# A change to a kernel

A Trainium2 kernel in raw Bass. Each change is traced through the code before it is run; then its result is given, and at the end why.

## The inputs

The reference program's inputs, by name, type and shape:

~~~text
L0_attn_x: float32 [8, 512, 128]
L0_attn_wq: float32 [128, 128]
L0_attn_bq: float32 [128]
L0_attn_wk: float32 [128, 128]
L0_attn_bk: float32 [128]
L0_attn_wv: float32 [128, 128]
L0_attn_bv: float32 [128]
L0_attn_wp: float32 [128, 128]
L0_attn_bp: float32 [128]
L0_ffn_weight: float32 [128, 128]
L0_ffn_bias: float32 [128]
~~~

## The kernel

This version passes the check below. Parts that the changes do not touch are left out, as marked.

~~~python
from contextlib import ExitStack
import numpy as np
import concourse.bass as bass
from concourse import mybir
F32 = mybir.dt.float32
F32R = mybir.dt.float32r
BF16 = mybir.dt.bfloat16
U32 = mybir.dt.uint32
ALU = mybir.AluOpType
ACT = mybir.ActivationFunctionType
X = mybir.AxisListType.X
P = 128
# ... lines 13 to 16 left out
N_HEAD = 16
# ... lines 18 to 21 left out
def build_layer(nc, x, xT_in, proj_wT, ffn_w, bias_cols, bias_rows, tables, out):
    B, T, C = x.shape
    H, D = N_HEAD, C // N_HEAD
    NT = T // P
    NP = H // 2
    NG = H // 4
    SLOTS = 10
    NB = C // BLOCK
    VW = 32
    assert C == P and D == 8 and NT == 4 and NG == 4 and B % 2 == 0
    q_dram = nc.dram_tensor("q_parts", (3, D, 2 * NP, T), BF16).ap()
    k_dram = nc.dram_tensor("k_parts", (3, D, 2 * NP, T), BF16).ap()
    with ExitStack() as ctx:
        def sb(name, shape, dt=F32):
            return ctx.enter_context(nc.sbuf_tensor(name, shape, dt))
        def ps(name, shape):
            return ctx.enter_context(nc.psum_tensor(name, shape, F32))
        def sem(name):
            return ctx.enter_context(nc.semaphore(name))
        tab = sb("tab", [P, 2 * T + 2 * P])
        cos, sin = tab[:, 0:T], tab[:, T:2 * T]
        ident = tab[:, 2 * T:2 * T + P]
        causal = tab[:, 2 * T + P:2 * T + 2 * P]
        ident_bf = sb("ident_bf", [P, P], BF16)
# ... lines 46 to 55 stand in the diff
        xT = [sb(f"xT{i}", [P, T]) for i in range(2)]
        rot_a = sb("rot_a", [P, 2, T])
        rot_b = sb("rot_b", [P, 2, T])
        part = sb("part", [P, 2, 3, T], BF16)
        qs = [sb(f"qs{i}", [P, NP, T], BF16) for i in range(2)]
        ks = [sb(f"ks{i}", [P, NP, 2, T], BF16) for i in range(2)]
        val = [sb(f"val{i}", [P, NT, H, VW]) for i in range(2)]
        rowmax = sb("rowmax", [P, 2, 2, 2, 2, 2 * NT, 2])
# ... lines 64 to 68 left out
        rden = sb("rden", [P, NT, 4])
        y_tok = sb("y_tok", [P, NT, H, D])
        backT = sb("backT", [P, T])
        x_res = sb("x_res", [P, NT, P])
        stats = sb("stats", [P, 2, NT, 6])
        mv = sb("mv", [P, 2, NT, 2])
        vpe = sb("vpe", [P, 2, NT])
        rstd = sb("rstd", [P, 2, NT])
        nmr = sb("nmr", [P, 2, NT])
        x1 = sb("x1", [P, NT, P])
        x1_bias = sb("x1_bias", [P, NT, P])
        fw_t = x1_bias[:, :, :].rearrange("p a (n c) -> p a n c", c=BLOCK)
        amax = sb("amax", [P, NT * NB])
        mxs = sb("mxs", [P, NT * NB])
        mxi = sb("mxi", [P, NT * NB])
        xq = sb("xq", [P, NT * NB, BLOCK])
        mag = sb("mag", [P, 2, NT * NB, BLOCK])
        rnd = sb("rnd", [P, 2, NT * NB, BLOCK])
        x2 = sb("x2", [P, NT, P])
        max_ps = [ps(f"max_ps{i}", [P, T]) for i in range(3)]
        exp_ps = [ps(f"exp_ps{i}", [P, T]) for i in range(2)]
        val_ps = ps("val_ps", [P, T])
        misc_ps = [ps(f"misc{i}", [P, T]) for i in range(2)]
# ... lines 92 to 105 left out
        constants_set = sem("constants_set")
# ... lines 107 to 121 left out
        max_split = sem("max_split")
        exp_full = sem("exp_full")
        exp_done = sem("exp_done")
        masked = sem("masked")
        val_full = sem("val_full")
        y_copied = sem("y_copied")
        rden_set = sem("rden_set")
        xb_done = sem("xb_done")
        st1_done = sem("st1_done")
        mv1_done = sem("mv1_done")
        vpe1_done = sem("vpe1_done")
        rstd1_done = sem("rstd1_done")
        nmr1_done = sem("nmr1_done")
        x1_done = sem("x1_done")
# ... lines 136 to 148 left out
        mv2_done = sem("mv2_done")
        vpe2_done = sem("vpe2_done")
        rstd2_done = sem("rstd2_done")
        nmr2_done = sem("nmr2_done")
# ... lines 153 to 156 left out
        EXP_SCALE = float(np.float32(1.0 / np.sqrt(D)))
# ... lines 158 to 165 left out
            return 16 * 8 * f - 16 * 2 * 2
        MISC = [((0, 1), "linear"), ((0, 3), "max"), ((0, 5), "q"), ((0, 7), "v"), ((0, 9), "y"),
                ((1, 1), "y_back"), ((1, 3), "max"), ((1, 5), "project"), ((1, 7), "k"), ((1, 9), "y"),
                ((2, 4), "max"), ((2, 9), "y"), ((3, 3), "max"), ((3, 8), "xd"), ((3, 9), "y")]
# ... lines 170 to 177 stand in the diff
                   "k_rest": (2, 6), "k_lo": (3, 2), "add_even": (2, 7), "add_odd": (2, 9), "sub_even": (2, 9),
                   "sub_odd": (2, 9), "dequantize": (3, 4), "bias2": (3, 6)}
        VALUES_AT = {0: [0], 2: [1], 6: [3, 2]}
        FRONT = ["q", "k"]
# ... lines 182 to 186 left out
        def misc_order(b):
            first, last = is_at(b, 0), is_at(b, B - 1)
            order = []
            for (g, k), what in MISC:
                if what in FRONT and not has_front(b) or last and (what in ("v", "xd") or what == "max" and g == NG - 1):
                    continue
                if what == "linear" and is_at(b, 1):
                    continue
                if first and (what in BACK or what == "y" and g == 0):
                    if what == "y_back":
                        order.append(((g, k), "weights"))
                    continue
                order.append(((g, k), what))
            return order
        def place(what, g=None):
            return [at for at, w in MISC if w == what and g in (None, at[0])][0]
        class Use:
            def __init__(self, at, before):
                self.bank, self.ps = at % 2, misc_ps[at % 2]
                self.before = at // 2 + before[at % 2]
                self.full, self.free = misc_full[self.bank], misc_free[self.bank]
            def filled(self, eng):
                eng.wait_ge(self.full, self.before + 1)
            def emptied(self, eng):
                eng.wait_ge(self.free, self.before + 1)
# ... lines 212 to 218 stand in the diff
        def misc_use(b, what, g=None):
            at = [place_at for place_at, _ in misc_order(b)].index(place(what, g))
            return Use(at, uses_before(b))
        TAIL = {what: Use(i, uses_before(B))
                for i, what in enumerate(["xd_before", "y", "linear_before", "y_back", "project", "xd", "linear"])}
# ... lines 224 to 229 left out
        def load_x(sp, f, par, use):
            use.filled(sp)
            sp.dma_start(xT[par][:, :], xT_in[f]).then_inc(x_loaded, 16)
        def send_max_rows(sp, b, g, use, par):
            use.emptied(sp)
# ... lines 235 to 238 left out
        def load_residual(sp, b):
            if not (is_at(b, 0)):
                sp.wait_ge(mv1_done, b)
            sp.dma_start(x_res[:, :, :], x_tiles[b]).then_inc(res_loaded, 16)
        def write_parts(sp, f, which):
            dram = (q_dram, k_dram)[which]
            ready = 2 * f + 1 + which
            if not is_at(f, 0):
                sp.wait_ge((q_stacked, k_stacked)[which], stacked_before(which, f))
            sp.wait_ge(lo_done, ready)
# ... lines 249 to 251 left out
        def stack(sp, f, par, which):
            arrived = PARTS_OUT[which] * (f + 1)
            if is_at(f, 0, 1):
                sp.wait_ge(cleared_stacks, 3 * (f + 1))
            elif which == 0:
                sp.wait_ge(exp_full, NG * SLOTS * (f - 1))
            sp.wait_ge(parts_out[which], arrived)
            done = (q_stacked, k_stacked)[which]
            if is_at(f, 0):
                stack_pairs(sp, par, which, 0, 2, first_stacked)
                stack_pairs(sp, par, which, 2, NP, done)
            else:
                stack_pairs(sp, par, which, 0, NP, done)
            if which == 0 and not is_at(f, 0, 1):
                for s in range(2):
                    m = 64 * s + ROW
                    sp.dma_start(qs[par][m:m + 2, :, :], ks[par][m + 2:m + 4, :, s, :]).then_inc(done, 16)
        def stack_pairs(sp, par, which, lo, hi, done):
            dram = (q_dram, k_dram)[which]
            for s in range(2):
                for at, first, n in BLOCKS[which]:
# ... lines 273 to 275 left out
                    sp.dma_start(to, src).then_inc(done, 16)
# ... lines 277 to 290 left out
        def _(sp):
            sp.dma_start(xT[0][:, :], xT_in[0]).then_inc(first_in, 16)
            sp.dma_start(wT[:, :, :], proj_wT).then_inc(first_in, 16)
# ... lines 294 to 297 left out
            stack(sp, 0, 0, 0)
            load_x(sp, 2, 0, BEFORE["v"])
            write_parts(sp, 1, 0)
            write_parts(sp, 1, 1)
            send_max_rows(sp, 0, 0, BEFORE["max"], 0)
            stack_ones(sp, 1)
            def body(b, par):
                if has_front(b) and not is_at(b, 0):
                    load_x(sp, b + 2, par, misc_use(b - 1, "v"))
                if not is_at(b, B - 1):
                    stack(sp, b + 1, 1 - par, 0)
                send_max_rows(sp, b, 1, misc_use(b, "max", 0), par)
                if not is_at(b, 0):
                    load_residual(sp, b - 1)
                if not is_at(b, B - 1):
                    stack(sp, b + 1, 1 - par, 1)
                send_max_rows(sp, b, 2, misc_use(b, "max", 1), par)
# ... lines 315 to 318 left out
                send_max_rows(sp, b, 3, misc_use(b, "max", 2), par)
                if has_front(b):
                    write_parts(sp, b + 2, 1)
                if not is_at(b, B - 1):
                    send_max_rows(sp, b + 1, 0, misc_use(b, "max", 3), 1 - par)
# ... lines 324 to 330 left out
        def rotate_sin(eng, f, which):
            eng.wait_ge(swapped, 2 * f + 1 + which)
            eng.tensor_tensor(rot_b[:, which, :], rot_b[:, which, :], sin, ALU.mult).then_inc(sine_done, 1)
        def rotate_sum(eng, f, which, use):
            use.emptied(eng)
            eng.wait_ge(sine_done, 2 * f + 1 + which)
            eng.tensor_tensor(rot_a[:, which, :], rot_a[:, which, :], rot_b[:, which, :], ALU.add)\
# ... lines 338 to 346 left out
        def over_scales(eng, b):
            eng.wait_ge(mxi_done, b + 1)
            inv = mxi[:, :].rearrange("p (n a) -> p n a", a=1).broadcast_to([P, NT * NB, BLOCK])
            eng.tensor_tensor(xq[:, :, :], x1[:, :, :].rearrange("p i (n c) -> p (i n) c", c=BLOCK), inv,
                            ALU.mult).then_inc(xq_done, 1)
        def dequantize(eng, b):
            eng.wait_ge(min_done, b + 1)
            s = mxs[:, :].rearrange("p (n a) -> p n a", a=1).broadcast_to([P, NT * NB, BLOCK])
            eng.tensor_tensor(rnd[:, 1, :, :], rnd[:, 0, :, :], s, ALU.mult).then_inc(xd_done, 1)
        @block.tensor
        def _(pe):
            def transposes(use, src):
                use.take(pe)
                for i in range(NT):
                    last = nc.tensor.transpose(use.ps[:, i * P:(i + 1) * P], src(i), ident)
                last.then_inc(use.full, 1)
            def project_front(f, use, w, par):
                if not is_at(f, 0):
                    pe.wait_ge(x_loaded, 16 * f)
                use.take(pe)
                nc.tensor.matmul(use.ps[:, :], wT[:, w, :], xT[par][:, :], start=True, stop=True)\
                    .then_inc(use.full, 1)
            def token_rows(use, source, weights):
                use.take(pe)
                for i in range(NT):
                    last = nc.tensor.matmul(use.ps[:, i * P:(i + 1) * P], source[:, i * P:(i + 1) * P],
                                            weights, start=True, stop=True)
                last.then_inc(use.full, 1)
            def score_unit(b, g, u, par):
                n = SLOTS * NG * b + SLOTS * g + u
# ... lines 377 to 404 left out
            def softmax_bank(b, g, k, par):
                n = NG * SLOTS * b + SLOTS * g + k
                if k == 0:
                    pe.wait_ge(maxrow_in, 32 * (NG * b + g + 1))
# ... lines 409 to 422 left out
            def value_part(b, g, j, par):
                n = NG * b + g
# ... lines 425 to 427 left out
                for c in range(4):
# ... lines 429 to 436 left out
                    last = nc.tensor.matmul(val_ps[32 * c:32 * c + VW, j * P:T],
                                            val[par][:, j, 4 * g + c, :], pr, start=j == 0, stop=j == 2,
                                            skip_group_check=True)
                if j == 2:
                    last.then_inc(val_full, 1)
            def turn_max(b, g, use):
                pe.wait_ge(max_split, NG * b + g + 1)
                use.take(pe)
                nc.tensor.matmul(use.ps[0:32, 0:P],
                                 rowmax_bf[:, g % 2, 1, :, :, :, 3].rearrange("p s a m -> p (s a m)"),
                                 ident_bf[:, :], start=True, stop=True).then_inc(use.full, 1)
            def turn_y(b, g, use):
                pe.wait_ge(y_copied, NG * b + g + 1)
                transposes(use, lambda i: y_raw[:, g % 2, i * P:(i + 1) * P])
            def turn_y_back(use, last_y):
                last_y.emptied(pe)
                transposes(use, lambda i: y_tok[:, i, :, :].rearrange("p h d -> p (h d)"))
            def project_out(use, turned):
                turned.emptied(pe)
                token_rows(use, backT, wT[:, WO, :])
            def turn_xd(b, use):
                pe.wait_ge(xd_done, b + 1)
                transposes(use, lambda i: rnd[:, 1, NB * i:NB * (i + 1), :].rearrange("p n c -> p (n c)"))
# ... lines 460 to 465 stand in the diff
                nc.tensor.transpose(use.ps[:, 0:P], fw_t[:, 3, :, :].rearrange("p n c -> p (n c)"),
                                    ident).then_inc(use.full, 1)
            pe.wait_ge(first_in, 16 * N_FIRST)
            project_front(0, BEFORE["q0"], WQ, 0)
            project_front(0, BEFORE["k0"], WK, 0)
            token_rows(BEFORE["v"], xT[0], wT[:, WV, :])
            project_front(1, BEFORE["q1"], WQ, 1)
            project_front(1, BEFORE["k1"], WK, 1)
            pe.wait_ge(masks_cast, 3)
            pe.wait_ge(ones_in[0], 16 * 2)
# ... lines 476 to 481 stand in the diff
                first = is_at(b, 0)
                order = dict(misc_order(b))
                for g in range(NG):
                    for k in range(SLOTS):
# ... lines 486 to 490 left out
                        if k in VALUES_AT and not (first and g == 0):
                            for j in VALUES_AT[k]:
                                if g == 0:
                                    value_part(b - 1, NG - 1, j, 1 - par)
                                else:
                                    value_part(b, g - 1, j, par)
                        what = order.get((g, k))
                        if what == "max":
                            turn_max(*((b, g + 1) if g < NG - 1 else (b + 1, 0)), misc_use(b, what, g))
                        if what == "y":
                            turn_y(*((b, g - 1) if g > 0 else (b - 1, NG - 1)), misc_use(b, what, g))
                        if what == "v":
                            token_rows(misc_use(b, "v"), xT[1 - par], wT[:, WV, :])
                        if what in ("q", "k"):
                            project_front(b + 2, misc_use(b, what), WQ if what == "q" else WK, par)
                        if what == "weights":
                            turn_weights(misc_use(b, "y_back"))
                        if what == "y_back":
                            turn_y_back(misc_use(b, "y_back"), misc_use(b, "y", 0))
                        if what == "project":
                            project_out(misc_use(b, "project"), misc_use(b, "y_back"))
                        if what == "xd":
                            turn_xd(b - 1, misc_use(b, "xd"))
                        if what == "linear":
                            linear(misc_use(b, "linear"), misc_use(b - 1, "xd"))
            for b in range(B):
                body(b, b % 2)
            for j in (0, 1, 3, 2):
                value_part(B - 1, NG - 1, j, 1)
            turn_xd(B - 2, TAIL["xd_before"])
            turn_y(B - 1, NG - 1, TAIL["y"])
# ... lines 522 to 527 left out
        def _(act):
            def copy_misc(use, dst, width=T):
                use.filled(act)
                nc.scalar.activation(dst, use.ps[:, 0:width], ACT.Copy).then_inc(use.free, 1)
            def swap(f, use, which, halves=(0, 1)):
                if 0 in halves:
                    use.filled(act)
                    if not is_at(f, 0):
                        act.wait_ge(parts_out[which], PARTS_OUT[which] * f)
                for h in halves:
                    to, at = 64 * h, 64 - 64 * h
                    last = nc.scalar.activation(rot_b[to:to + 64, which, :], use.ps[at:at + 64, :],
                                                ACT.Identity, bias=bcol[at:at + 64, which:which + 1])
                if 1 in halves:
                    last.then_inc(swapped, 1)
            def split_hi(f, which):
                act.wait_ge(rotated, 2 * f + 1 + which)
                nc.scalar.activation(part[:, which, 0, :], rot_a[:, which, :], ACT.Copy).then_inc(hi_done, 1)
            def split_mid(f, which):
                act.wait_ge(rest_done, 2 * f + 1 + which)
                nc.scalar.activation(part[:, which, 1, :], rot_b[:, which, :], ACT.Copy).then_inc(mid_done, 1)
            def max_rows(b, g, use):
                n = NG * b + g
                use.filled(act)
                if not (is_at(b, 0) and g == 0):
                    act.wait_ge(maxrow_in, 32 * n)
                nc.scalar.activation(maxrow[:, g % 2, :], use.ps[0:32, 0:P], ACT.Copy).then_inc(use.free, 1)
            def exponentials(b, g, k):
                n = NG * SLOTS * b + SLOTS * g + k
                act.wait_ge(exp_full, n + 1)
                if k == 0 and not (is_at(b, 0) and g < 2):
                    act.wait_ge(val_full, NG * b + g - 1)
                nc.scalar.activation(prob[g % 2][:, k, :], exp_ps[k % 2][:, :], ACT.Exp,
                                     scale=EXP_SCALE).then_inc(exp_done, 1)
            def copy_y(b, g):
# ... lines 563 to 568 stand in the diff
                    one = nc.scalar.activation(h[:, i, :], h[:, i, :], ACT.Identity,
                                               bias=nmr[:, which, i:i + 1], scale=rstd[:, which, i:i + 1])
                if last:
                    one.then_inc(done, 1)
            act.dma_start(tab[:, 2 * T:], tables[:, 2 * T:]).then_inc(first_in, 16)
            act.dma_start(bcol[:, :], bias_cols).then_inc(first_in, 16)
            act.dma_start(brow[:, :, :], bias_rows).then_inc(const_in, 16)
            act.dma_start(fw[:, :, :], ffn_w.rearrange("o (n c) -> o n c", c=BLOCK)).then_inc(const_in, 16)
            swap(0, BEFORE["q0"], 0)
            swap(0, BEFORE["k0"], 1)
            split_hi(0, 0)
            split_hi(0, 1)
# ... lines 581 to 586 stand in the diff
            split_hi(1, 0)
            split_hi(1, 1)
            split_mid(1, 0)
            split_mid(1, 1)
            max_rows(0, 0, BEFORE["max"])
            def body(b, par):
                order = dict(misc_order(b))
                for g in range(NG):
                    for k in range(SLOTS):
                        exponentials(b, g, k)
                        if order.get((g, k)) == "max":
                            if g < NG - 1:
                                max_rows(b, g + 1, misc_use(b, "max", g))
                            else:
# ... lines 601 to 606 stand in the diff
                                    swap(b + 2, misc_use(b, "q"), 0, (h,))
                                if (g, k) == ACT_AT["k_swap"][h]:
                                    swap(b + 2, misc_use(b, "k"), 1, (h,))
                            if (g, k) == ACT_AT["q_hi"]:
# ... lines 611 to 617 left out
                        if is_at(b, 0):
                            if (g, k) == ACT_AT["y_back"]:
                                copy_misc(misc_use(b, "y_back"), fwT[:, :], P)
                        else:
                            if (g, k) == ACT_AT["y_back"]:
                                copy_misc(misc_use(b, "y_back"), backT[:, :])
                            if (g, k) in ACT_AT["norm1"]:
                                i = ACT_AT["norm1"].index((g, k))
                                norm(b - 1, 0, x1, [i], nmr1_done, x1_done, i == NT - 1)
                            if (g, k) == ACT_AT["xd"] and not is_at(b, B - 1):
                                copy_misc(misc_use(b, "xd"), backT[:, :])
                        if not is_at(b, 0, 1) and (g, k) in ACT_AT["norm2"]:
                            i = ACT_AT["norm2"].index((g, k))
                            norm(b - 2, 1, x2, [i], nmr2_done, x2_done, i == NT - 1)
            for b in range(B):
                body(b, b % 2)
            copy_y(B - 1, NG - 1)
            copy_misc(TAIL["xd_before"], backT[:, :])
            copy_misc(TAIL["y_back"], backT[:, :])
            norm(B - 1, 0, x1, (0, 1), nmr1_done, x1_done)
            norm(B - 2, 1, x2, range(NT), nmr2_done, x2_done)
            copy_misc(TAIL["xd"], backT[:, :])
            norm(B - 1, 1, x2, (0, 1), nmr2_done, x2_done)
        @block.vector
        def _(dve):
            V = nc.vector
            def rotate_cos(f, use, which):
# ... lines 645 to 660 stand in the diff
                nm = rowmax[:, g % 2, 0, :, 0, :, 0].rearrange("p s (q i) -> p s q i", q=2)
                def reduce(to, scores):
                    return V.tensor_reduce(to, scores, X, ALU.max)
                if u < 4:
# ... lines 665 to 673 left out
            def split_maxima(b, g):
                n = NG * b + g + 1
                whole = rowmax[:, g % 2, 0, :, 0, :, :]
                twice = whole[:, :, :, 0:1].rearrange("p s m (a o) -> p a s m o", a=1)\
                    .broadcast_to([P, 2, 2, 2 * NT, 1])
                dve.wait_ge(max_done, SLOTS * n)
                V.tensor_reduce(rowmax_bf[:, g % 2, :, :, 0, :, 3], twice, X, ALU.max, negate=True)\
                    .then_inc(max_hi_done, 1)
                dve.wait_ge(max_hi_done, n)
                with nc.allow_low_precision(reason="the middle part of a maximum split in parts"):
                    V.tensor_reduce(rowmax_bf[:, g % 2, 1, :, 1, :, 3], whole, X, ALU.add, negate=True)\
                        .then_inc(max_split, 1)
            def norm_y(b, g, use):
                use.filled(dve)
                src = use.ps[:, :].rearrange("p (i c w) -> p i c w", i=NT, w=VW)
                V.reciprocal(rden[:, :, :], src[:, :, :, D]).then_inc(rden_set, 1)
                dve.wait_ge(rden_set, NG * b + g + 1)
                r = rden[:, :, :].rearrange("p i (c a) -> p i c a", a=1).broadcast_to([P, NT, 4, D])
                V.tensor_tensor(y_tok[:, :, 4 * g:4 * g + 4, :], src[:, :, :, 0:D], r, ALU.mult)\
                    .then_inc(use.free, 1)
            def add_residual(b, use, h, other, other_ready):
                use.filled(dve)
# ... lines 696 to 698 left out
                V.tensor_tensor(h[:, :, :], use.ps[:, :].rearrange("p (i c) -> p i c", i=NT), other[:, :, :],
                                ALU.add).then_inc(use.free, 1)
            def row_stats(b, use, which, h, st_done):
                use.emptied(dve)
                for i in range(NT):
                    last = V.bn_stats(stats[:, which, i, :], h[:, i, :])
                last.then_inc(st_done, 1)
            def moments(b, which, st_done, mv_done):
                dve.wait_ge(first_in, 16 * N_FIRST)
                dve.wait_ge(st_done, b + 1)
# ... lines 709 to 718 stand in the diff
                                           nmr[:, which, i:i + 1], ALU.mult, ALU.add)
                last.then_inc(tail_step, 1)
            def block_scales(b):
                dve.wait_ge(x1_done, b + 1)
                V.tensor_reduce(amax[:, :], x1[:, :, :].rearrange("p i (n c) -> p (i n) c", c=BLOCK), X,
                                ALU.max, apply_absolute_value=True).then_inc(amax_done, 1)
                dve.wait_ge(amax_done, b + 1)
                V.tensor_scalar(mxs[:, :], amax[:, :], 1.0 / FP6_MAX, SCALE_FLOOR, ALU.mult, ALU.max)\
                    .then_inc(mxs_done, 1)
                dve.wait_ge(mxs_done, b + 1)
                V.reciprocal(mxi[:, :], mxs[:, :]).then_inc(mxi_done, 1)
            def binades(b):
                dve.wait_ge(xq_done, b + 1)
                V.tensor_scalar(mag[:, 1, :, :].bitcast(U32), xq[:, :, :].bitcast(U32), EXPONENT_BITS, None,
                                ALU.bitwise_and).then_inc(expo_done, 1)
            def magic(b):
                dve.wait_ge(expo_done, b + 1)
                V.tensor_scalar(mag[:, 0, :, :], mag[:, 1, :, :], 1.0, MAGIC, ALU.max, ALU.mult)
                V.tensor_scalar(mag[:, 1, :, :], mag[:, 1, :, :], 1.0, MAGIC_ODD, ALU.max, ALU.mult)\
                    .then_inc(mag_done, 1)
            def lower(b):
                dve.wait_ge(rnd_done, b + 1)
                V.tensor_tensor(rnd[:, 0, :, :], rnd[:, 0, :, :], rnd[:, 1, :, :], ALU.min)\
                    .then_inc(min_done, 1)
            def quantize_weights():
                amx, scl, inv = fw_s[:, 0, :], fw_s[:, 1, :], fw_s[:, 2, :]
                a, m, r, o = (fw_t[:, i, :, :] for i in range(4))
                def spread(v):
                    return v.rearrange("p (n a) -> p n a", a=1).broadcast_to([P, NB, BLOCK])
# ... lines 748 to 750 left out
                step(1, V.tensor_reduce(amx, fw[:, :, :], X, ALU.max, apply_absolute_value=True))
                step(2, V.tensor_scalar(scl, amx, 1.0 / FP6_MAX, SCALE_FLOOR, ALU.mult, ALU.max))
                step(3, V.reciprocal(inv, scl))
                step(4, V.tensor_tensor(a, fw[:, :, :], spread(inv), ALU.mult))
                step(5, V.tensor_scalar(m.bitcast(U32), a.bitcast(U32), EXPONENT_BITS, None, ALU.bitwise_and))
                step(6, V.tensor_scalar(m, m, 1.0, None, ALU.max))
                step(7, V.scalar_tensor_tensor(r, m, MAGIC, a, ALU.mult, ALU.add))
                step(8, V.scalar_tensor_tensor(r, m, -MAGIC, r, ALU.mult, ALU.add))
                step(9, V.scalar_tensor_tensor(o, m, MAGIC_ODD, a, ALU.mult, ALU.add))
                step(10, V.scalar_tensor_tensor(o, m, -MAGIC_ODD, o, ALU.mult, ALU.add))
                step(11, V.tensor_tensor(o, o, r, ALU.min))
                step(12, V.tensor_tensor(o, o, spread(scl), ALU.mult))
            V.memset(ks[0][:, :, 0, :].bitcast(F32), 0.0).then_inc(cleared_stacks, 1)
            V.memset(rowmax[:, :, :, :, :, :, :], 0.0).then_inc(rowmax_cleared, 1)
# ... lines 765 to 767 left out
            for which, use in enumerate((BEFORE["q0"], BEFORE["k0"])):
                rotate_cos(0, use, which)
                rotate_sin(dve, 0, which)
                rotate_sum(dve, 0, which, use)
            split_rest(dve, 0, 0)
# ... lines 773 to 779 stand in the diff
            rotate_cos(1, BEFORE["k1"], 1)
            rotate_sin(dve, 1, 1)
            for u in range(SLOTS):
                row_maxima(0, 0, u)
# ... lines 784 to 789 stand in the diff
                order = dict(misc_order(b))
                for g in range(NG):
                    for k in range(SLOTS):
                        if g < 2:
# ... lines 794 to 800 left out
                        what = order.get((g, k))
                        if what == "y":
                            if last and g > 0:
                                misc_use(b, "y", g - 1).emptied(dve)
                            norm_y(*((b, g - 1) if g > 0 else (b - 1, NG - 1)), misc_use(b, "y", g))
                        if has_front(b):
# ... lines 807 to 814 stand in the diff
                            add_residual(b - 2, misc_use(b, "linear"), x2, x1_bias, x1b_done)
                        if not first:
                            if (g, k) == DVE_AT["stats1"]:
# ... lines 818 to 825 stand in the diff
                                binades(b - 1)
                            if (g, k) == DVE_AT["magic"]:
                                magic(b - 1)
                            if (g, k) == DVE_AT["lower"]:
                                lower(b - 1)
                        if not is_at(b, 0, 1):
                            if (g, k) == DVE_AT["stats2"]:
# ... lines 833 to 840 stand in the diff
            norm_y(B - 1, NG - 1, TAIL["y"])
            add_residual(B - 2, TAIL["linear_before"], x2, x1_bias, x1b_done)
            add_residual(B - 1, TAIL["project"], x1, x_res, xb_done)
            row_stats(B - 1, TAIL["project"], 0, x1, st1_done)
# ... lines 845 to 854 stand in the diff
            binades(B - 1)
            magic(B - 1)
            dve.wait_ge(mag_done, B)
            V.tensor_tensor(rnd[:, 0, :, :], xq[:, :, :], mag[:, 0, :, :], ALU.add).then_inc(tail_step, 1)
            dve.wait_ge(tail_step, 2)
            V.tensor_tensor(rnd[:, 0, :, :], rnd[:, 0, :, :], mag[:, 0, :, :], ALU.subtract).then_inc(tail_step, 1)
            dve.wait_ge(tail_step, 3)
            lower(B - 1)
            dequantize(dve, B - 1)
# ... lines 864 to 870 stand in the diff
        def _(gp):
            G = nc.gpsimd
            def mask(b, g, m):
                n = NG * SLOTS * b + SLOTS * g
                gp.wait_ge(masks_cast, 3)
                gp.wait_ge(exp_done, n + 2 * m + 2)
# ... lines 877 to 881 left out
                else:
                    at = pr[:, 8:10, :].rearrange("p j (w c) -> p (j w) c", c=2 * P)[:, :, 0:P]
                    pattern = [[0, 4], [1, P]]
                G.affine_select(out=at, in_=at, compare_op=ALU.is_ge, fill=0.0, base=0, pattern=pattern,
# ... lines 886 to 900 stand in the diff
                    gp.wait_ge(mv2_done, b)
                bias = brow[:, 2, :].rearrange("p (a c) -> p a c", a=1).broadcast_to([P, NT, P])
                G.tensor_tensor(x1_bias[:, :, :], x1[:, :, :], bias, ALU.add).then_inc(x1b_done, 1)
            def round_add(b, odd):
                gp.wait_ge(mag_done, b + 1)
                G.tensor_tensor(rnd[:, odd, :, :], xq[:, :, :], mag[:, odd, :, :], ALU.add).then_inc(add_done, 1)
            def round_sub(b, odd):
                gp.wait_ge(add_done, 2 * b + 1 + (odd if not is_at(b, B - 1) else 0))
                less = G.tensor_tensor(rnd[:, odd, :, :], rnd[:, odd, :, :], mag[:, odd, :, :], ALU.subtract)
                if odd:
                    less.then_inc(rnd_done, 1)
            G.memset(qs[0][:, :, :].bitcast(F32), 0.0).then_inc(cleared_stacks, 1)
            G.memset(ks[0][:, :, 1, :].bitcast(F32), 0.0).then_inc(cleared_stacks, 1)
# ... lines 914 to 919 stand in the diff
            gp.wait_ge(first_in, 16 * N_FIRST)
            G.tensor_copy(ident_bf[:, :], ident).then_inc(masks_cast, 1)
            for w in range(2):
                G.tensor_copy(causal_bf[:, w, :], causal).then_inc(masks_cast, 1)
            rotate_sum(gp, 1, 0, BEFORE["q1"])
            rotate_sum(gp, 1, 1, BEFORE["k1"])
            split_rest(gp, 1, 0)
            split_rest(gp, 1, 1)
            split_lo(gp, 1, 0)
            split_lo(gp, 1, 1)
            for h in range(2):
                G.memset(ks[1][:, :, h, :].bitcast(F32), 0.0).then_inc(cleared_stacks, 1)
            G.memset(qs[1][:, :, :].bitcast(F32), 0.0).then_inc(cleared_stacks, 1)
            def body(b, par):
                for g in range(NG):
                    for k in range(SLOTS):
                        if k % 2 == 1:
                            mask(b, g, k // 2)
                        if has_front(b):
                            if (g, k) == POOL_AT["q_sin"]:
                                rotate_sin(gp, b + 2, 0)
                            if (g, k) == POOL_AT["k_sin"]:
                                rotate_sin(gp, b + 2, 1)
                            if (g, k) == POOL_AT["q_sum"]:
                                rotate_sum(gp, b + 2, 0, misc_use(b, "q"))
                            if (g, k) == POOL_AT["k_sum"]:
                                rotate_sum(gp, b + 2, 1, misc_use(b, "k"))
                            if (g, k) == POOL_AT["q_rest"]:
                                split_rest(gp, b + 2, 0)
                            if (g, k) == POOL_AT["k_rest"]:
                                split_rest(gp, b + 2, 1)
                            if (g, k) == POOL_AT["q_lo"]:
                                split_lo(gp, b + 2, 0)
                            if (g, k) == POOL_AT["k_lo"]:
                                split_lo(gp, b + 2, 1)
                        if not is_at(b, 0):
# ... lines 956 to 962 stand in the diff
                                round_add(b - 1, 0)
                            if (g, k) == POOL_AT["add_odd"]:
                                round_add(b - 1, 1)
                            if (g, k) == POOL_AT["sub_even"]:
                                round_sub(b - 1, 0)
                            if (g, k) == POOL_AT["sub_odd"]:
                                round_sub(b - 1, 1)
                            if (g, k) == POOL_AT["dequantize"]:
                                dequantize(gp, b - 1)
# ... lines 972 to 988 stand in the diff
    i = np.arange(half, dtype=np.float32)
    theta = (np.float32(1.0) / np.power(np.float32(10000.0), np.float32(2.0) * i / np.float32(D))).astype(np.float32)
    angle = np.arange(T, dtype=np.float32)[:, None] * theta[None, :]
    c, s = np.cos(angle).astype(np.float32), np.sin(angle).astype(np.float32)
    p = np.arange(C)
    d2, odd = p % (C // 2) // N_HEAD, p // (C // 2)
    cos = c[:, d2].T
    sin = s[:, d2].T * np.where(odd == 0, -1.0, 1.0).astype(np.float32)[:, None]
    ident = np.eye(C, dtype=np.float32)
    causal = np.where(np.arange(C)[None, :] > np.arange(C)[:, None], np.float32(NEG), np.float32(0.0))
    return np.ascontiguousarray(np.concatenate([cos, sin, ident, causal], axis=1).astype(np.float32))
def kernel(L0_attn_x, L0_attn_wq, L0_attn_bq, L0_attn_wk, L0_attn_bk, L0_attn_wv, L0_attn_bv, L0_attn_wp,
# ... lines 1001 to 1003 left out
    x = np.ascontiguousarray(L0_attn_x)
    B, T, C = x.shape
    D = C // N_HEAD
    p = np.arange(C)
    head = 2 * (p % (N_HEAD // 2)) + p % N_HEAD // (N_HEAD // 2)
    order = head * D + 2 * (p % (C // 2) // N_HEAD) + p // (C // 2)
    wq, wk, wv, wp = (np.asarray(w) for w in (L0_attn_wq, L0_attn_wk, L0_attn_wv, L0_attn_wp))
# ... lines 1011 to 1017 stand in the diff
              "bias_rows": rows, "tables": constants(T, C)}
    nc = bacc.Bacc("TRN2", target_bir_lowering=False, num_devices=1)
    aps = [nc.dram_tensor(n, a.shape, mybir.dt.from_np(a.dtype), kind="ExternalInput").ap()
           for n, a in arrays.items()]
# ... lines 1022 to 1025 left out
~~~

## The check

Each version is built for the chip and then run in the instruction-level simulator with its race detector on. The run must end, and the outputs must be finite and agree with the reference within bounds. A version can fail by a data race, a semaphore race, a deadlock, NaN or inf, wrong values, a read of memory that it has not written, or a refusal by the build. The simulator fills memory that was never written with NaN and refuses most reads of bytes that still belong to an earlier tile. The race detector takes semaphore waits and drains, with what follows from them, as order. Queue order serves between TensorE's matmuls and transposes, except in the row-tile case below; on another engine it does not order a compute instruction's write after an earlier compute instruction's read, whatever the distance. It also counts as data races, when nothing orders them, two engines on one PSUM bank and 32-partition quadrant, reads included; two matmuls from different row tiles of one tiling mode into one bank and quadrant; and two Pool instructions in which different Q7 cores both read or both write the same 16 partitions, the cores being counted from each operand's start partition. A wait on an engine's compute instruction covers its earlier compute instructions. Most reads of SBUF or PSUM bytes last written under another tensor's name are refused, padding included.

## Change 1, to the kernel above

~~~diff
--- before.py
+++ after.py
@@ -46,10 +46,11 @@
         causal_bf = sb("causal_bf", [P, 2, P], BF16)
         wT = sb("wT", [P, 4, P])
         WQ, WK, WV, WO = range(4)
-        bcol = sb("bcol", [P, 2])
+        bcol = sb("bcol", [P, 3])
         brow = sb("brow", [P, 3, P])
         eps4 = sb("eps4", [P, NT])
         half4 = sb("half4", [P, NT])
+        minus4 = sb("minus4", [P, NT])
         fw = sb("fw", [P, NB, BLOCK])
         fw_s = sb("fw_s", [P, 4, NB])
         fwT = sb("fwT", [P, P])
@@ -170,8 +171,8 @@
         ACT_AT = {"q_swap": [(0, 5), (0, 6)], "k_swap": [(1, 8), (1, 9)], "y_back": (1, 1), "q_hi": (1, 2), "q_mid": (1, 6), "k_hi": (2, 5), "k_mid": (2, 9),
                   "xd": (3, 8), "norm1": [(2, 0), (2, 1), (2, 2), (2, 3)],
                   "norm2": [(0, 8), (0, 9), (1, 0), (1, 4)]}
-        DVE_AT = {"stats2": (0, 2), "moments2": (0, 4), "q_cos": (0, 7), "shift2": (0, 8),
-                  "stats1": (1, 6), "moments1": (1, 7), "k_cos": (2, 0), "shift1": (2, 0),
+        DVE_AT = {"stats2": (0, 2), "moments2": (0, 4), "q_cos": (0, 7),
+                  "stats1": (1, 6), "moments1": (1, 7), "k_cos": (2, 0),
                   "block_scales": (2, 4), "binades": (2, 6), "magic": (2, 7), "lower": (3, 4)}
         POOL_AT = {"deviation2": (0, 5), "q_sin": (0, 8), "q_sum": (0, 9), "bias1": (1, 2), "q_rest": (1, 4), "q_lo": (1, 9),
                    "deviation1": (1, 8), "k_sin": (2, 1), "k_sum": (2, 2), "over_scales": (2, 4),
@@ -212,7 +213,7 @@
             def take(self, eng):
                 if self.before > 0:
                     eng.wait_ge(self.free, self.before)
-        BEFORE = {what: Use(i, (0, 0)) for i, what in enumerate(["q0", "k0", "v", "q1", "k1", "max"])}
+        BEFORE = {what: Use(i, (0, 0)) for i, what in enumerate(["q0", "k0", "v", "q1", "k1", "max", "bias"])}
         def uses_before(b):
             counts = [len(BEFORE)] + [len(misc_order(a)) for a in range(b)]
             return [sum((n + 1 - bank) // 2 for n in counts) for bank in range(2)]
@@ -460,6 +461,10 @@
             def linear(use, turned):
                 turned.emptied(pe)
                 token_rows(use, backT, fwT[:, :])
+            def value_bias(use):
+                use.take(pe)
+                nc.tensor.matmul(use.ps[:, 0:P], bcol[:, 2:3].broadcast_to([P, P]), wT[:, WO, :], start=True,
+                                 stop=True).then_inc(use.full, 1)
             def turn_weights(use):
                 pe.wait_ge(fw_step, 12)
                 use.take(pe)
@@ -476,6 +481,7 @@
             for u in range(SLOTS):
                 score_unit(0, 0, u, 0)
             turn_max(0, 0, BEFORE["max"])
+            value_bias(BEFORE["bias"])
             for u in range(SLOTS):
                 score_unit(0, 1, u, 0)
             def body(b, par):
@@ -563,6 +569,14 @@
                 n = NG * b + g
                 act.wait_ge(val_full, n + 1)
                 nc.scalar.activation(y_raw[:, g % 2, :], val_ps[:, :], ACT.Copy).then_inc(y_copied, 1)
+            def set_values(f, use, par):
+                use.filled(act)
+                if f < 2:
+                    act.wait_ge(constants_set, 2)
+                else:
+                    act.wait_ge(val_full, NG * (f - 1))
+                nc.scalar.activation(val[par][:, :, :, 0:D], use.ps[:, :].rearrange("p (i h d) -> p i h d", i=NT, d=D),
+                                     ACT.Copy).then_inc(use.free, 1)
             def norm(b, which, h, tiles, ready, done, last=True):
                 act.wait_ge(ready, b + 1)
                 for i in tiles:
@@ -581,6 +595,7 @@
             split_mid(0, 0)
             split_mid(0, 1)
             write_parts(act, 0, 1)
+            set_values(0, BEFORE["v"], 0)
             swap(1, BEFORE["q1"], 0)
             swap(1, BEFORE["k1"], 1)
             stack(act, 0, 0, 1)
@@ -601,6 +616,8 @@
                                 max_rows(b + 1, 0, misc_use(b, "max", g))
                         if k == 7 and not (is_at(b, 0) and g == 0):
                             copy_y(*((b, g - 1) if g > 0 else (b - 1, NG - 1)))
+                        if order.get((g, k)) == "v":
+                            set_values(b + 1, misc_use(b, "v"), 1 - par)
                         if has_front(b):
                             for h in range(2):
                                 if (g, k) == ACT_AT["q_swap"][h]:
@@ -645,16 +662,6 @@
                 dve.wait_ge(swapped, 2 * f + 1 + which)
                 V.scalar_tensor_tensor(rot_a[:, which, :], use.ps[:, :], bcol[:, which:which + 1], cos,
                                        ALU.add, ALU.mult).then_inc(use.free, 1)
-            def set_values(f, use, par):
-                use.filled(dve)
-                if f < 2:
-                    dve.wait_ge(constants_set, 2)
-                else:
-                    dve.wait_ge(val_full, NG * (f - 1))
-                bias = brow[:, 0, :].rearrange("p (a h d) -> p a h d", a=1, d=D).broadcast_to([P, NT, H, D])
-                V.tensor_tensor(val[par][:, :, :, 0:D],
-                                use.ps[:, :].rearrange("p (i h d) -> p i h d", i=NT, d=D), bias,
-                                ALU.add).then_inc(use.free, 1)
             def row_maxima(b, g, u):
                 dve.wait_ge(max_full, SLOTS * NG * b + SLOTS * g + u + 1)
                 bank, _ = max_bank(g, u)
@@ -709,10 +716,6 @@
                 for i in range(NT):
                     last = V.bn_aggr(mv[:, which, i, :], stats[:, which, i, :])
                 last.then_inc(mv_done, 1)
-            def shift(b, which, rstd_done, done):
-                dve.wait_ge(rstd_done, b + 1)
-                V.scalar_tensor_tensor(nmr[:, which, :], mv[:, which, :, 0], -1.0, rstd[:, which, :],
-                                       ALU.mult, ALU.mult).then_inc(done, 1)
             def norm_rest(which, h):
                 for i in (2, 3):
                     last = V.tensor_scalar(h[:, i, :], h[:, i, :], rstd[:, which, i:i + 1],
@@ -773,7 +776,6 @@
             split_rest(dve, 0, 1)
             split_lo(dve, 0, 0)
             split_lo(dve, 0, 1)
-            set_values(0, BEFORE["v"], 0)
             quantize_weights()
             rotate_cos(1, BEFORE["q1"], 0)
             rotate_sin(dve, 1, 0)
@@ -784,6 +786,10 @@
             split_maxima(0, 0)
             for u in range(SLOTS):
                 row_maxima(0, 1, u)
+                if u == 5:
+                    BEFORE["bias"].filled(dve)
+                    V.tensor_tensor(brow[:, 0, :], BEFORE["bias"].ps[:, 0:P], brow[:, 1, :], ALU.add)\
+                        .then_inc(BEFORE["bias"].free, 1)
             split_maxima(0, 1)
             def body(b, par):
                 first, last = is_at(b, 0), is_at(b, B - 1)
@@ -807,8 +813,6 @@
                             for which, name in enumerate("qk"):
                                 if (g, k) == DVE_AT[name + "_cos"]:
                                     rotate_cos(b + 2, misc_use(b, name), which)
-                        if what == "v":
-                            set_values(b + 1, misc_use(b, "v"), 1 - par)
                         if what == "project":
                             add_residual(b - 1, misc_use(b, "project"), x1, x_res, xb_done)
                         if what == "linear":
@@ -818,8 +822,6 @@
                                 row_stats(b - 1, misc_use(b, "project"), 0, x1, st1_done)
                             if (g, k) == DVE_AT["moments1"]:
                                 moments(b - 1, 0, st1_done, mv1_done)
-                            if (g, k) == DVE_AT["shift1"]:
-                                shift(b - 1, 0, rstd1_done, nmr1_done)
                             if (g, k) == DVE_AT["block_scales"]:
                                 block_scales(b - 1)
                             if (g, k) == DVE_AT["binades"]:
@@ -833,8 +835,6 @@
                                 row_stats(b - 2, misc_use(b, "linear"), 1, x2, st2_done)
                             if (g, k) == DVE_AT["moments2"]:
                                 moments(b - 2, 1, st2_done, mv2_done)
-                            if (g, k) == DVE_AT["shift2"]:
-                                shift(b - 2, 1, rstd2_done, nmr2_done)
             for b in range(B):
                 body(b, b % 2)
             misc_use(B - 1, "y", NG - 1).emptied(dve)
@@ -845,10 +845,8 @@
             moments(B - 1, 0, st1_done, mv1_done)
             row_stats(B - 2, TAIL["linear_before"], 1, x2, st2_done)
             moments(B - 2, 1, st2_done, mv2_done)
-            shift(B - 1, 0, rstd1_done, nmr1_done)
             dve.wait_ge(nmr1_done, B)
             norm_rest(0, x1)
-            shift(B - 2, 1, rstd2_done, nmr2_done)
             dve.wait_ge(tail_step, 1)
             block_scales(B - 1)
             over_scales(dve, B - 1)
@@ -864,7 +862,6 @@
             add_residual(B - 1, TAIL["linear"], x2, x1_bias, x1b_done)
             row_stats(B - 1, TAIL["linear"], 1, x2, st2_done)
             moments(B - 1, 1, st2_done, mv2_done)
-            shift(B - 1, 1, rstd2_done, nmr2_done)
             dve.wait_ge(nmr2_done, B)
             norm_rest(1, x2)
         @block.gpsimd
@@ -886,15 +883,19 @@
                                 channel_multiplier=-1).then_inc(masked, 1)
             def bias_residual(b):
                 gp.wait_ge(res_loaded, 16 * (b + 1))
+                BEFORE["bias"].emptied(gp)
                 if not (is_at(b, 0)):
                     gp.wait_ge(mv1_done, b)
-                bias = brow[:, 1, :].rearrange("p (a c) -> p a c", a=1).broadcast_to([P, NT, P])
+                bias = brow[:, 0, :].rearrange("p (a c) -> p a c", a=1).broadcast_to([P, NT, P])
                 G.tensor_tensor(x_res[:, :, :], x_res[:, :, :], bias, ALU.add).then_inc(xb_done, 1)
-            def deviation(b, which, ready, mid, done):
+            def deviation(b, which, ready, mid, done, shifted):
                 gp.wait_ge(ready, b + 1)
-                G.tensor_tensor(vpe[:, which, :], mv[:, which, :, 1], eps4[:, :], ALU.add).then_inc(mid, 1)
+                G.tensor_tensor(vpe[:, which, :], mv[:, which, :, 1], eps4[:, :], ALU.add)
+                G.tensor_tensor(nmr[:, which, :], mv[:, which, :, 0], minus4[:, :], ALU.mult).then_inc(mid, 1)
                 gp.wait_ge(mid, b + 1)
                 G.tensor_tensor(rstd[:, which, :], vpe[:, which, :], half4[:, :], ALU.pow).then_inc(done, 1)
+                gp.wait_ge(done, b + 1)
+                G.tensor_tensor(nmr[:, which, :], nmr[:, which, :], rstd[:, which, :], ALU.mult).then_inc(shifted, 1)
             def bias_x1(b):
                 gp.wait_ge(x1_done, b + 1)
                 if not (is_at(b, 0)):
@@ -914,6 +915,7 @@
             G.memset(ones_bf, 1.0).then_inc(ones_set, 1)
             G.memset(eps4[:, :], LN_EPS).then_inc(constants_set, 1)
             G.memset(half4[:, :], -0.5).then_inc(stored, 1)
+            G.memset(minus4[:, :], -1.0)
             for v in val:
                 last = G.memset(v[:, :, :, D:VW], 1.0)
             last.then_inc(constants_set, 1)
@@ -956,7 +958,7 @@
                             if (g, k) == POOL_AT["bias1"]:
                                 bias_residual(b - 1)
                             if (g, k) == POOL_AT["deviation1"]:
-                                deviation(b - 1, 0, mv1_done, vpe1_done, rstd1_done)
+                                deviation(b - 1, 0, mv1_done, vpe1_done, rstd1_done, nmr1_done)
                             if (g, k) == POOL_AT["over_scales"]:
                                 over_scales(gp, b - 1)
                             if (g, k) == POOL_AT["add_even"]:
@@ -972,17 +974,17 @@
                             if (g, k) == POOL_AT["bias2"] and not is_at(b, B - 1):
                                 bias_x1(b - 1)
                         if not is_at(b, 0, 1) and (g, k) == POOL_AT["deviation2"]:
-                            deviation(b - 2, 1, mv2_done, vpe2_done, rstd2_done)
+                            deviation(b - 2, 1, mv2_done, vpe2_done, rstd2_done, nmr2_done)
             for b in range(B):
                 body(b, b % 2)
             bias_x1(B - 2)
             bias_residual(B - 1)
-            deviation(B - 1, 0, mv1_done, vpe1_done, rstd1_done)
-            deviation(B - 2, 1, mv2_done, vpe2_done, rstd2_done)
+            deviation(B - 1, 0, mv1_done, vpe1_done, rstd1_done, nmr1_done)
+            deviation(B - 2, 1, mv2_done, vpe2_done, rstd2_done, nmr2_done)
             round_add(B - 1, 1)
             round_sub(B - 1, 1)
             bias_x1(B - 1)
-            deviation(B - 1, 1, mv2_done, vpe2_done, rstd2_done)
+            deviation(B - 1, 1, mv2_done, vpe2_done, rstd2_done, nmr2_done)
 def constants(T, C):
     D = C // N_HEAD
     half = D // 2
@@ -1011,7 +1013,7 @@
     bq, bk = np.asarray(L0_attn_bq), np.asarray(L0_attn_bk)
     proj = np.ascontiguousarray(np.stack(
         [wq[order].T, wk[order].T, wv.T, wp.T], axis=1))
-    cols = np.ascontiguousarray(np.stack([bq[order], bk[order]], axis=1))
+    cols = np.ascontiguousarray(np.stack([bq[order], bk[order], np.asarray(L0_attn_bv)], axis=1))
     rows = np.ascontiguousarray(np.broadcast_to(
         np.stack([np.asarray(L0_attn_bv), np.asarray(L0_attn_bp), np.asarray(L0_ffn_bias)])[None], (P, 3, C)))
     arrays = {"x": x, "xT": np.ascontiguousarray(x.transpose(0, 2, 1)), "proj_wT": proj, "ffn_w": np.ascontiguousarray(L0_ffn_weight), "bias_cols": cols,
~~~

### Trace

1. Hunks in order.
- bcol becomes [P,3]; minus4 [P,NT] is new.
- The DVE_AT keys shift1 and shift2 go.
- BEFORE gains "bias", index 6.
- PE gains value_bias: one matmul into misc bank 0 from bcol column 2 and wT[:,WO,:], called after turn_max(0,0).
- set_values moves from DVE to ACT, loses its bias add, and is called at start-up and at each "v" place.
- DVE loses shift everywhere. At u == 5 of row_maxima(0,1,u) it writes brow[:,0,:] from the bias bank plus brow[:,1,:].
- Pool's bias_residual waits for that and reads brow row 0. deviation now also computes nmr and increments nmr1_done or nmr2_done. minus4 is memset.
- Host: cols gets a third column, bv.

2. Misc use counts. Indices 0, 2, 4, 6 (q0, v, k1, bias) are on bank 0; 1, 3, 5 (k0, q1, max) are on bank 1. For bias, `before = 6 // 2 + 0 = 3`. uses_before(0) gives (7+1)//2 = 4 for bank 0 and 7//2 = 3 for bank 1. In body(0) the first use is max at (0,3): bank 0, before 4, so take waits for free >= 4, which is the bias copy. Body uses start again at bank 0, as `at % 2` says. The counts agree.

3. Does start-up lock up? PE's value_bias needs free[0] >= 3: q0 by rotate_cos, v by ACT, k1 by rotate_cos(1). All of these precede split_maxima(0,0), on which turn_max(0,0) already waits. DVE then needs bias filled at u = 5; PE fills it before score_unit(0,1,0), so DVE does not hold it back. ACT's set_values(0) stands after write_parts(act,0,1), which needs lo_done from DVE; DVE reaches split_lo(0,1) without v. Its constants_set >= 2 comes from Pool memsets placed before `gp.wait_ge(first_in, ...)`. ACT then does swap(1,...). k1's project waits for free[0] >= 2, which ACT has now given. No cycle.

4. The bias matmul's operands: lhsT is `bcol[:, 2:3].broadcast_to([P, P])`, K=128, M=128 at step 0 along the free dimension, fp32; rhs is [128,128] fp32; the output is 512 bytes in one bank. Both loads were awaited by `pe.wait_ge(first_in, 16 * N_FIRST)`. start=True clears the bank's bits, and no other group is open there. The result on every row is sum_k bv[k]*wp.T[k,n]. The denominators come from the ones columns, so the attention weights sum to 1 and the value bias passes through the attention unchanged. bv is unpermuted, like wv.T and wp.T. The algebra holds, with small rounding changes ahead of the quantizer.

5. Is brow loaded when DVE reads row 1 and overwrites row 0? brow arrives under const_in. The removed set_values(0) read brow with no printed const_in wait, and it stood before quantize_weights, which reads fw on the same semaphore. The wait itself is in left-out lines; both earlier DVE readers needed it well ahead of u = 5. Row 0 had no reader other than the removed set_values. Pool's read comes after `BEFORE["bias"].emptied(gp)`, free[0] >= 4, which only the brow write can complete: PE cannot fill a later bank-0 use before it. DVE takes one PSUM and one SBUF input, which is legal.

6. set_values on ACT. The output is val[par][:,:,:,0:D], 4-byte words in SBUF; the input is a PSUM bank with three free dimensions. Trips: f=0 and f=1 wait for constants_set 2; the memsets cover columns D:VW, disjoint from 0:D. For f=2 (b=1), val_full >= 4 covers all groups of batch 0, the last reader of val[0]. The last call is f = B-1 in b = B-2, since "v" is dropped at B-1. Could ACT stall in b=1 at (0,7)? copy_y, just above, already waits for val_full = 4, produced by PE at k=6. In b = 2 to B-3, v has index 3 on bank 1; the earlier user is max at (0,3), emptied by ACT itself. In b = 0 and 1 it has index 2 on bank 0, again after max. exponentials(0,7) comes before the v copy, so PE may run two banks ahead. PE's lookahead lines 486-490 are left out, but exp_ps has two banks. PE's reader of val comes much later, after takes of the same bank that include v's free. Closed.

7. What goes with DVE's removed set_values? The waits on v filled, constants_set and val_full. DVE no longer touches val. norm_y still waits for its own filled, which comes after PE's reads of y_tok on the in-order TensorE. Nothing printed on DVE depended on the lost ones.

8. deviation. The first Pool op writes vpe without an increment; the second writes nmr = mean * -1 and increments mid. A wait on mid covers the earlier instruction, so pow reads a finished vpe. `gp.wait_ge(done, b + 1)` then orders rstd before the in-place product, and mid ordered nmr's first write. All operands start at partition 0, so cores keep their own 16 partitions. ACT reads rstd after nmr_done, which follows the done wait.

9. Is minus4 ordered before its read? The memset has no increment, but Pool's mask waits for masks_cast 3, incremented by later Pool instructions, before any deviation. That covers it.

10. Write after read on nmr. Pool's first nmr write follows `gp.wait_ge(ready, b + 1)`, the same point after which rstd is overwritten; ACT's norm reads both in the same instructions and DVE's norm_rest likewise. The order through x1_done or x2's storing that rstd needs serves nmr too, though lines 696-698 are left out.

11. mv column 0 is now read by Pool. For which=0, mv is rewritten after DVE's block_scales has waited for x1_done, which follows nmr1_done. For which=1, the next x2 must follow the store of the old one, thus x2_done and nmr2_done. In the tail, moments(B-1,1) follows add_residual(B-1) on x2, which takes x1b_done; Pool's bias_x1(B-1) comes after deviation(B-2,1).

12. Removed DVE waits on rstd_done. Between (2,0) and (2,4) DVE runs row maxima and k_cos; rot_a's reuse goes through swapped and parts_out. After (0,8), x1's rewrite at (1,5) takes xb_done from Pool at (1,2), later than Pool's old x1 reads. block_scales regains order through x1_done. Nothing is exposed.

13. Counts in the tail: nmr1_done reaches B after deviation(B-1,0); nmr2_done reaches B-1, then B. The DVE moments of both precede `dve.wait_ge(nmr1_done, B)`. ACT's norm(B-2,1) waits for B-1. No cycle. Space grows by a few dozen bytes.

14. Weighing: no printed line yields a fault. The riskiest new access is Pool's early nmr write against ACT's previous norm, closed by `gp.wait_ge(ready, b + 1)`. Residual doubt lies in the step-0 stationary operand and in left-out waits. The forecast is a pass.

Verdict before the run: it passes the check (chance of passing: 83 in 100).

### Result

The version passed the check. It also gave the right result on a Trainium2 chip.

## Why change 1 passed

A near version deadlocked:

~~~text
DeadlockException: Deadlock detected!
simulate(): machine quiescent with 40 timeline(s) still parked — deadlock:
  core 0 I-106: parked on SemWait { wait: SyncWait { sync_type: semaphore, id: 121, ant_name: Some("misc_free0"), wait_mode: sem_ge_imm, wait_value: Some(5), wait_reg: None }, receive_overhead_ns: 0 }
  core 0 I-3799: parked on SemWait { wait: SyncWait { sync_type: semaphore, id: 119, ant_name: Some("misc_full0"), wait_mode: sem_ge_imm, wait_value: Some(5), wait_reg: None }, receive_overhead_ns: 4 }
[cut]
~~~

From that version to this one:

~~~diff
--- before.py
+++ after.py
@@ -128,5 +128,4 @@
         y_copied = sem("y_copied")
         rden_set = sem("rden_set")
-        bias_folded = sem("bias_folded")
         xb_done = sem("xb_done")
         st1_done = sem("st1_done")
@@ -791,5 +790,5 @@
                     BEFORE["bias"].filled(dve)
                     V.tensor_tensor(brow[:, 0, :], BEFORE["bias"].ps[:, 0:P], brow[:, 1, :], ALU.add)\
-                        .then_inc(bias_folded, 1)
+                        .then_inc(BEFORE["bias"].free, 1)
             split_maxima(0, 1)
             def body(b, par):
@@ -885,5 +884,5 @@
             def bias_residual(b):
                 gp.wait_ge(res_loaded, 16 * (b + 1))
-                gp.wait_ge(bias_folded, 1)
+                BEFORE["bias"].emptied(gp)
                 if not (is_at(b, 0)):
                     gp.wait_ge(mv1_done, b)
~~~

The easiest break is the bookkeeping of misc bank 0. `BEFORE` gains "bias" at index 6, so `value_bias` is the fourth use of that bank after q0, v and k1. `uses_before(0)` then gives (7+1)//2 = 4, and every later bank-0 use counts on four releases. The fourth is the `.then_inc(BEFORE["bias"].free, 1)` on the DVE add into `brow[:, 0, :]`. The rule comes from the code: `take` waits on `free` for all uses before it, so each use must increment it once.

The near version put that increment on `bias_folded` instead. `misc_free0` then stops at 3, while the first body use, max at (0,3), needs 4 in `take`. PE never fills the bank. The message agrees: I-3799 waits for `misc_full0` >= 5, the `filled` of a use with `before` 4 (likely ACT's `max_rows`), and I-106 waits for `misc_free0` >= 5, its `emptied` (likely SP's `send_max_rows`). PE's own wait for 4 is not in the printed part.

In the passing version the same increment also orders Pool's read: `BEFORE["bias"].emptied(gp)` waits for 4, and the brow write supplies the fourth release.

The trace in hindsight. The forecast was right. Step 2 decided it: `before` 3 for bias, 4 for max at (0,3), and "which is the bias copy" names the release that the near version lacked. Step 5 ties Pool's read to the same count. Step 14 ranks the early nmr write as riskiest; the run of the near version shows that the bank count could break just as easily.

One small slip, step 13: "a few dozen bytes"; the tensors add 4 + 16 = 20 bytes per partition before any padding.

Step 5 rested on an unprinted `const_in` wait, step 6 partly on the left-out lookahead lines, and step 10 on the left-out lines in `add_residual`. The pass settles these for the simulator, and the chip gave the right result. It also settles the doubt over the step-0 stationary operand.

To carry over. When a new use joins a sequence whose waits are computed from how many uses came before, check that its last reader increments that sequence's own release semaphore exactly once, and recount the first wait after it.
